# A change to a kernel

A Trainium2 kernel in Tile for eight cores. Each change is traced through the code before it is run; then its result is given, and at the end why.

## The inputs

From the reference program:

~~~python
kernel_name = 'mk_sandwich_d1_jaxref_r4_c40fd2'
_drawn_inputs = setup_float32
def setup_float32(seed: int=0):
    np.random.seed(seed)
    _w = jnp.asarray
    def _L0_attn_setup():
        import jax, jax.numpy as jnp
        import numpy as np
        D, E, N, D_DELTA, D_CONV = (512, 1024, 16, 128, 4)
        B_SZ, L = (1, 512)
        EPS = 1e-05
        def _silu(x):
            return x * jax.nn.sigmoid(x)
        key = jax.random.key(0)
        ks = jax.random.split(key, 16)
        s = lambda k, shape, scale: jax.random.normal(k, shape, dtype=jnp.float32) * scale
        return {'resid': s(ks[0], (B_SZ, L, D), 1.0), 'norm_w': jnp.ones((D,), jnp.float32), 'W_skip': s(ks[1], (D, E), D ** (-0.5)), 'W_in': s(ks[2], (D, E), D ** (-0.5)), 'conv_w': s(ks[3], (D_CONV, 1, E), D_CONV ** (-0.5)), 'conv_b': s(ks[4], (E,), 0.02), 'W_delta_1': s(ks[5], (E, D_DELTA), E ** (-0.5)), 'W_delta_2': s(ks[6], (D_DELTA, E), D_DELTA ** (-0.5)), 'b_delta_2': s(ks[7], (E,), 0.02), 'W_B': s(ks[8], (E, N), E ** (-0.5)), 'W_C': s(ks[9], (E, N), E ** (-0.5)), 'A_log': s(ks[10], (E, N), 0.5), 'W_D': jnp.ones((E,), jnp.float32), 'W_out': s(ks[11], (E, D), E ** (-0.5))}
    _L0_attn_in = _L0_attn_setup()
    def _L0_ffn_setup():
        import jax, jax.numpy as jnp
        import numpy as np
        TOP_K = 8
        key = jax.random.key(0)
        k1, k2, k3 = jax.random.split(key, 3)
        B, S, H, E = (4, 1024, 512, 64)
        hidden_states = jax.random.normal(k1, (B, S, H), dtype=jnp.float32)
        router_weight = jax.random.normal(k2, (E, H), dtype=jnp.float32)
        router_bias = jnp.zeros((E,), dtype=jnp.float32)
        expert_bias = jax.random.normal(k3, (E, H), dtype=jnp.float32) * 0.1
        return {'hidden_states': hidden_states, 'router_weight': router_weight, 'router_bias': router_bias, 'expert_bias': expert_bias}
    _L0_ffn_in = _L0_ffn_setup()
    _d = {'L0_attn_resid': _L0_attn_in['resid'], 'L0_attn_norm_w': _L0_attn_in['norm_w'], 'L0_attn_W_skip': _L0_attn_in['W_skip'], 'L0_attn_W_in': _L0_attn_in['W_in'], 'L0_attn_conv_w': _L0_attn_in['conv_w'], 'L0_attn_conv_b': _L0_attn_in['conv_b'], 'L0_attn_W_delta_1': _L0_attn_in['W_delta_1'], 'L0_attn_W_delta_2': _L0_attn_in['W_delta_2'], 'L0_attn_b_delta_2': _L0_attn_in['b_delta_2'], 'L0_attn_W_B': _L0_attn_in['W_B'], 'L0_attn_W_C': _L0_attn_in['W_C'], 'L0_attn_A_log': _L0_attn_in['A_log'], 'L0_attn_W_D': _L0_attn_in['W_D'], 'L0_attn_W_out': _L0_attn_in['W_out'], 'L0_ffn_router_weight': _L0_ffn_in['router_weight'], 'L0_ffn_router_bias': _L0_ffn_in['router_bias'], 'L0_ffn_expert_bias': _L0_ffn_in['expert_bias']}
    _x0 = _d['L0_attn_resid']
    _d['L0_attn_resid'] = jax.random.normal(jax.random.fold_in(jax.random.key(0), 1), (2, 2048, 512), dtype=_x0.dtype)
    del _x0
    return _d
def setup_float32(seed=0):
    import zlib
    import numpy as np
    out = dict(_drawn_inputs(seed))
    spreads = {'L0_attn_norm_w': (1.0, 0.2), 'L0_attn_W_D': (1.0, 0.2), 'L0_ffn_router_bias': (0.0, 2.0)}
    factors = {'L0_attn_conv_b': 5.701, 'L0_attn_b_delta_2': 22.238}
    for name, (base, spread) in spreads.items():
        noise = np.random.default_rng([zlib.crc32(name.encode()), seed]).standard_normal(out[name].shape)
        drawn = base * np.exp(spread * noise) if base else spread * noise
        out[name] = jnp.asarray(drawn.astype(out[name].dtype))
    for name, factor in factors.items():
        out[name] = (out[name] * factor).astype(out[name].dtype)
    return out
def setup_inputs():
    return {k: jnp.asarray(v).astype(jnp.bfloat16) for k, v in setup_float32(0).items()}
~~~

## The kernel

This version passes the check below.

~~~python
from contextlib import ExitStack
import numpy as np
import concourse.bass as bass
from concourse import mybir
BF = mybir.dt.bfloat16
F32 = mybir.dt.float32
ACT = mybir.ActivationFunctionType
OP = mybir.AluOpType
AX = mybir.AxisListType
GROUPS = [list(range(8))]
EPS = 1e-5
def input_shard_spec():
    all8 = ("core_a", "core_b", "hbm")
    return {
        "L0_attn_resid": ("core_a", None, None),
        "L0_attn_W_delta_2": (None, all8),
        "L0_attn_b_delta_2": (all8,),
        "L0_attn_A_log": (all8, None),
        "L0_attn_W_D": (all8,),
    }
def kernel(tc, ins, outs):
    nc = tc.nc
    resid = ins["L0_attn_resid"]
    out = outs[0]
    NCH = 4
    with ExitStack() as es:
        cst = es.enter_context(tc.sbuf_pool(name="cst", bufs=1))
        wk = es.enter_context(tc.sbuf_pool(name="wk", bufs=2))
        pg = es.enter_context(tc.psum_pool(name="pg", bufs=1))
        def psum(shape, dt=F32, tag="ps", bufs=2):
            return pg.tile(shape, dt, name=tag, tag=tag, bufs=bufs)
        ones = cst.tile([128, 512], BF, name="ones")
        nc.vector.memset(ones[:], 1.0)
        xh = cst.tile([16, 512], BF, name="xh")
        nc.gpsimd.memset(xh[:], 0.0)
        rows = cst.tile([64, 128], BF, name="rows")
        nc.gpsimd.memset(rows[:], 0.0)
        j = nc.sync.partition_id() % 4
        xa = cst.tile([128, NCH, 512], BF, name="xa")
        rv = resid[0].rearrange("(c r) d -> r c d", c=NCH)
        nc.sync.dma_start(out=xa[:, 0, :], in_=rv[bass.ds(j * 128, 128), 0, :])
        nc.sync.dma_start(out=xh[0:3, :], in_=resid[0, bass.ds(j * 125 + (j // 2) * 3 + (j // 3) * 3, 3), :])
        hv = resid[0, 509 : 509 + 1536, :].rearrange("(c r) d -> r c d", c=3)
        for c in range(3):
            nc.sync.dma_start(out=xh[3 + 3 * c : 6 + 3 * c, :], in_=hv[bass.ds(j * 128, 3), c, :])
        mtab = nc.inline_tensor(np.array([[0.0], [1.0], [1.0], [1.0]], dtype=np.float32), name="halomask")
        mask = cst.tile([128, 1], F32, name="mask")
        nc.sync.dma_start(out=mask[:], in_=mtab[bass.ds(j, 1), :].to_broadcast([128, 1]))
        win = cst.tile([128, 4, 1024], BF, name="win")
        wsk = cst.tile([128, 4, 1024], BF, name="wsk")
        wd1 = cst.tile([128, 8, 128], BF, name="wd1")
        wbc = cst.tile([128, 8, 32], BF, name="wbc")
        wd2 = cst.tile([128, 128], BF, name="wd2")
        alog = cst.tile([128, 16], BF, name="alog")
        wout = cst.tile([128, 8, 512], BF, name="wout")
        rw = cst.tile([64, 512], BF, name="rw")
        rb = cst.tile([128, 64], BF, name="rb")
        eb = cst.tile([64, 512], BF, name="eb")
        cbr = cst.tile([128, 1024], BF, name="cbr")
        nc.vector.memset(cbr[:], 0.0)
        nc.scalar.dma_start(out=rows[0:32, :], in_=ins["L0_attn_conv_w"].rearrange("k o (e p) -> (k o e) p", p=128))
        nc.scalar.dma_start(out=rows[32:36, :], in_=ins["L0_attn_norm_w"].rearrange("(k p) -> k p", p=128))
        for h in range(2):
            nc.scalar.dma_start(out=win[:, 2 * h : 2 * h + 2, :], in_=ins["L0_attn_W_in"].rearrange("(k p) e -> p k e", p=128)[:, 2 * h : 2 * h + 2, :])
        nc.gpsimd.dma_start(out=alog[:], in_=ins["L0_attn_A_log"][:, :])
        nc.gpsimd.dma_start(out=rows[44:45, :], in_=ins["L0_attn_b_delta_2"][None, :])
        nc.gpsimd.dma_start(out=rows[45:46, :], in_=ins["L0_attn_W_D"][None, :])
        nc.sync.dma_start(out=wd1[:], in_=ins["L0_attn_W_delta_1"].rearrange("(k p) e -> p k e", p=128))
        nc.sync.dma_start(out=cbr[0:1, :], in_=ins["L0_attn_conv_b"][None, :])
        nc.sync.dma_start(out=xa[:, 1:NCH, :], in_=rv[bass.ds(j * 128, 128), 1:NCH, :])
        nc.sync.dma_start(out=wbc[:, :, 0:16], in_=ins["L0_attn_W_B"].rearrange("(k p) e -> p k e", p=128))
        nc.sync.dma_start(out=wbc[:, :, 16:32], in_=ins["L0_attn_W_C"].rearrange("(k p) e -> p k e", p=128))
        nc.sync.dma_start(out=wd2[:], in_=ins["L0_attn_W_delta_2"][:, :])
        nc.sync.dma_start(out=wsk[:], in_=ins["L0_attn_W_skip"].rearrange("(k p) e -> p k e", p=128))
        nc.sync.dma_start(out=wout[:], in_=ins["L0_attn_W_out"].rearrange("(k p) e -> p k e", p=128))
        nc.sync.dma_start(out=rw[:], in_=ins["L0_ffn_router_weight"][:, :])
        nc.sync.dma_start(out=rb[:], in_=ins["L0_ffn_router_bias"][None, :].to_broadcast([128, 64]))
        nc.sync.dma_start(out=eb[:], in_=ins["L0_ffn_expert_bias"][:, :])
        ET = mybir.EngineType
        es.enter_context(tc.manual_schedule(engines={ET.PE, ET.Activation, ET.DVE, ET.Pool}))
        def warm(n):
            w = psum([128, 512], tag="tp", bufs=1)
            for _ in range(n):
                nc.tensor.matmul(w[:], ones[:, 0:128], ones[:], start=True, stop=True)
        warm(18)
        ident = cst.tile([128, 128], BF, name="ident")
        nc.gpsimd.affine_select(out=ident[:], in_=ones[:, 0:128], pattern=[[-1, 128]], compare_op=OP.is_equal, fill=0.0, base=0, channel_multiplier=1)
        mhalf = cst.tile([128, 2], F32, name="mhalf")
        nc.vector.memset(mhalf[:], -0.5)
        halves = cst.tile([128, 128], BF, name="halves")
        nc.vector.memset(halves[:], 0.5)
        cols = cst.tile([128, 64], F32, name="cols")
        colsb = cst.tile([128, 64], BF, name="colsb")
        cdiag = cst.tile([128, 33, 128], BF, name="cdiag")
        def columns():
            rp = psum([128, 64], BF)
            nc.tensor.transpose(rp[:], rows[:], ident[0:64, 0:64])
            nc.vector.tensor_copy(cols[:], rp[:])
            nc.vector.tensor_scalar(colsb[:], rp[:], 0.5, None, OP.mult)
        def conv_diags():
            cd = cdiag[:, 0:32, :].rearrange("p (k e) f -> p k e f", k=4)
            cb = colsb[:, 0:32].rearrange("p (k e) -> p k e", k=4)
            for h in range(2):
                nc.gpsimd.affine_select(
                    out=cd[:, :, 4 * h : 4 * h + 4, :], in_=cb[:, :, 4 * h : 4 * h + 4, None].to_broadcast([128, 4, 4, 128]),
                    pattern=[[0, 4], [0, 4], [-1, 128]], compare_op=OP.is_equal, fill=0.0, base=0, channel_multiplier=1)
            nc.gpsimd.affine_select(
                out=cdiag[:, 32, :], in_=cols[:, 45:46].to_broadcast([128, 128]),
                pattern=[[-1, 128]], compare_op=OP.is_equal, fill=0.0, base=0, channel_multiplier=1)
        negA = cst.tile([128, 16], F32, name="negA")
        dummy = cst.tile([128, 2], F32, name="dummy")
        def table(f):
            nc.scalar.activation(dummy[:, 0:1], ones[:, 0:1], f)
        def rsqrt_(dst, src, P):
            nc.gpsimd.tensor_tensor(dst, src, mhalf[:P, 0 : src.shape[1]], OP.pow)
        def stats(src, P, tag):
            st = wk.tile([128, 6], F32, name="st" + tag)
            mv = wk.tile([128, 2], F32, name="mv" + tag, bufs=NCH)
            nc.vector.bn_stats(st[:P], src)
            nc.vector.bn_aggr(mv[:P], st[:P])
            return mv
        def front_norm(src, P, tag):
            mv = stats(src, P, tag)
            t = wk.tile([128, 2], F32, name="t" + tag)
            nc.vector.tensor_scalar(t[:P, 0:1], mv[:P, 1:2], 1.0 + EPS, EPS * EPS, OP.mult, OP.add)
            nc.vector.tensor_scalar(t[:P, 1:2], mv[:P, 1:2], EPS, None, OP.add)
            r = wk.tile([128, 2], F32, name="r" + tag, bufs=NCH)
            rsqrt_(r[:P], t[:P], P)
            yield
            xn = wk.tile([128, 512], BF, name="xn" + tag, bufs=3 if P == 128 else 1)
            nc.vector.tensor_scalar(xn[:P], src, mv[:P, 0:1], r[:P, 0:1], OP.subtract, OP.mult)
            yield xn, mv, r
        xT = cst.tile([128, 4, NCH, 131], BF, name="xT")
        sk = cst.tile([128, 8, NCH, 128], BF, name="sk")
        xl = cst.tile([128, NCH, 512], BF, name="xl")
        xns = {}
        def norm_src(c):
            return (xh[:], 16, "h") if c == "h" else (xa[:, c, :], 128, "f")
        def norm_stats(cs):
            gs = [front_norm(*norm_src(c)) for c in cs]
            for g in gs:
                next(g)
            for c, g in zip(cs, gs):
                xns[c] = next(g)
        def norm_T(c):
            xn, mv, r = xns[c]
            tp = psum([128, 4, 128], BF)
            for k in range(4):
                nc.tensor.transpose(tp[:, k, :], xn[:, k * 128 : k * 128 + 128], ident[:])
            nc.vector.tensor_tensor(xT[:, :, c, 3:131], tp[:], cols[:, 32:36, None].to_broadcast([128, 4, 128]), OP.mult)
        def norm_xl(c):
            xn, mv, r = xns[c]
            nc.gpsimd.tensor_scalar(xl[:, c, :], xa[:, c, :], mv[:, 0:1], r[:, 1:2], OP.subtract, OP.mult)
        def halo_T():
            xnh = xns["h"][0]
            hp = psum([128, 4, 16], BF)
            for k in range(4):
                nc.tensor.transpose(hp[:, k, :], xnh[0:16, k * 128 : k * 128 + 128], ident[0:16, 0:16])
            nc.vector.tensor_tensor(
                xT[:, :, :, 0:3], hp[:, :, 0:12].rearrange("p k (c t) -> p k c t", c=4),
                cols[:, 32:36, None, None].to_broadcast([128, 4, 4, 3]), OP.mult)
            nc.vector.tensor_scalar(xT[:, :, 0, 0:3], xT[:, :, 0, 0:3], mask[:, 0:1], None, OP.mult)
        Xs, Gs = {}, {}
        def XG(c):
            return Xs[c], Gs[c]
        fr = {}
        def front_in(c, g, tag="ps", bufs=2):
            if g == 0:
                fr[c] = wk.tile([128, 8, 131], BF, name="xin", bufs=1)
            xin = fr[c]
            g0 = 3 * g
            gn = min(3, 8 - g0)
            ip = psum([128, 3, 131], tag=tag, bufs=bufs)
            for e in range(gn):
                for k in range(4):
                    nc.tensor.matmul(ip[:, e], win[:, k, (g0 + e) * 128 : (g0 + e) * 128 + 128], xT[:, k, c, :], start=(k == 0), stop=(k == 3))
            yield
            nc.scalar.activation(xin[:, g0 : g0 + gn], ip[:, 0:gn], ACT.Copy)
            yield
        def front_conv(c, g, silu, tag="ps", bufs=2):
            if g == 0:
                fr[c] = (fr[c], wk.tile([128, 8, 128], BF, name="xs", bufs=2))
            xin, xs = fr[c]
            cp = psum([128, 4, 128], tag=tag, bufs=bufs)
            for e in range(4):
                et = 4 * g + e
                nc.tensor.matmul(cp[:, e], cbr[:, et * 128 : et * 128 + 128], halves[:], start=True, stop=False)
                for k in range(4):
                    nc.tensor.matmul(cp[:, e], cdiag[:, k * 8 + et, :], xin[:, et, k : k + 128], start=False, stop=(k == 3))
            yield
            o = xs[:, 4 * g : 4 * g + 4]
            if silu:
                nc.scalar.activation(o, cp[:], ACT.Silu, scale=2.0)
                yield
            else:
                th = wk.tile([128, 4, 128], F32, name="tanh", bufs=1)
                nc.scalar.activation(th[:], cp[:], ACT.Tanh)
                yield True
                nc.vector.scalar_tensor_tensor(o, th[:], 1.0, cp[:], OP.add, OP.mult)
        def front_proj(c, tag="ps", bufs=2):
            xs = fr[c][1]
            G = wk.tile([128, 160], BF, name="G", bufs=2)
            dp = psum([128, 160], tag=tag, bufs=bufs)
            for et in range(8):
                nc.tensor.matmul(dp[:, 0:128], wd1[:, et, :], xs[:, et, :], start=(et == 0), stop=(et == 7))
            for et in range(8):
                nc.tensor.matmul(dp[:, 128:160], xs[:, et, :], wbc[:, et, :], start=(et == 0), stop=(et == 7))
            yield
            nc.scalar.activation(G[:], dp[:], ACT.Copy)
            fr[c] = (xs, G)
            yield
        def exchange(c):
            xs, G = fr[c]
            X = wk.tile([128, 8, 128], BF, name="X", bufs=3)
            GA = wk.tile([128, 8, 160], BF, name="GA", bufs=3)
            with tc.collective(replica_groups=GROUPS, shared_outs=[X[:], GA[:]], sems=2) as cc:
                i1 = cc.remote_dma_broadcast_einops(GA[:], G[:], remote_sem=cc.sems[1], repeat="R P F -> S P R F")
                i0 = cc.remote_dma_broadcast_einops(X[:], xs[:], remote_sem=cc.sems[0], rearrange="R P S F -> S P R F")
                cc.wait_inc(cc.sems[1], i1, acquire=[GA[:]])
                cc.wait_inc(cc.sems[0], i0, acquire=[X[:]])
            Xs[c], Gs[c] = X, GA
        def skip(c, g):
            sp = psum([128, 4, 128])
            for e in range(4):
                et = 4 * g + e
                for k in range(4):
                    nc.tensor.matmul(sp[:, e], wsk[:, k, et * 128 : et * 128 + 128], xT[:, k, c, 3:131], start=(k == 0), stop=(k == 3))
            yield
            th = wk.tile([128, 4, 128], F32, name="tanh", bufs=1)
            nc.scalar.activation(th[:], sp[:], ACT.Tanh, scale=0.5)
            yield True
            nc.vector.scalar_tensor_tensor(sk[:, 4 * g : 4 * g + 4, c, :], th[:], 1.0, sp[:], OP.add, OP.mult)
        pos = ""
        def goto(p, times=1):
            for _ in range(times):
                yield
                while pos != p:
                    yield
        held = 0
        def slots(p, n=1):
            while held + n > 2:
                yield from goto(p)
        def hold(n):
            nonlocal held
            held += n
        def in_step(*groups):
            for g in groups:
                yield from goto("P")
                yield from slots("P")
                next(g)
                dve = next(g)
                if dve:
                    hold(1)
                    yield from goto("D", 2)
                    hold(-1)
                for _ in g:
                    pass
        def in_pairs(g0, g1):
            for g in (g0, g1):
                yield from goto("P")
                yield from slots("P")
                next(g)
                next(g)
                hold(1)
            for g, n in ((g0, 2), (g1, 1)):
                yield from goto("D", n)
                for _ in g:
                    pass
                hold(-1)
        def at_once(*groups):
            for g in groups:
                for _ in g:
                    pass
        KD, KC = 5, 5
        DB, DC = {}, {}
        def diag(q, which):
            c, p = divmod(q, 8)
            _, GA = XG(c)
            D = wk.tile([128, 2, 8, 128], BF, name="D" + "BC"[which], bufs=(KD, KC)[which])
            o = 128 + 16 * which + 2 * p
            for i in range(2):
                nc.gpsimd.affine_select(
                    out=D[:, i], in_=GA[:, :, o + i : o + i + 1].to_broadcast([128, 8, 128]),
                    pattern=[[0, 8], [-1, 128]], compare_op=OP.is_equal, fill=0.0, base=0, channel_multiplier=1)
            (DB, DC)[which][q] = D
        state = cst.tile([128, 16, 2], F32, name="state")
        pre = {}
        late = False
        active = []
        def scan_pre(c):
            nonlocal late
            X, GA = XG(c)
            d = wk.tile([128, 2, 512], F32, name="d")
            head = c == 0
            if not head:
                yield from goto("P")
                yield from slots("P", 2)
                hold(2)
            dps = []
            for b in range(2):
                dps.append(psum([128, 4, 128]))
                nc.tensor.matmul(dps[b][:], wd2[:], GA[:, 4 * b : 4 * b + 4, 0:128], start=True, stop=True)
            if not head:
                yield from goto("F")
                hold(-2)
            for b in range(2):
                nc.scalar.activation(d[:, b, :].rearrange("p (r f) -> p r f", r=4), dps[b][:], ACT.Softplus, bias=cols[:, 44:45])
            late = not head
            dxT = wk.tile([128, 8, 128], BF, name="dxT")
            pre[c] = (d, dxT)
            if head:
                st_a(0)
                st_a(1)
                st_a(2)
            else:
                yield from goto("D", 2 if c == 1 else 1)
            dx = wk.tile([128, 8, 128], BF, name="dx", bufs=1)
            eng = nc.vector if c < 2 else nc.gpsimd
            for b in range(2):
                eng.tensor_tensor(dx[:, 4 * b : 4 * b + 4], d[:, b, :].rearrange("p (r f) -> p r f", r=4), X[:, 4 * b : 4 * b + 4, :], OP.mult)
            g = scan_pre_T(c, dx, dxT)
            if head:
                run(g)
            else:
                active.append(g)
        def scan_pre_T(c, dx, dxT):
            head = c == 0
            if not head:
                yield from goto("P", 1 if c < 2 else 4)
            for b in range(2):
                yield from slots("EP"[b == 0])
                tp = psum([128, 4, 128], BF)
                for r in range(4):
                    nc.tensor.transpose(tp[:, r, :], dx[:, 4 * b + r, :], ident[:])
                if head:
                    nc.vector.tensor_copy(dxT[:, 4 * b : 4 * b + 4], tp[:])
                else:
                    nc.scalar.activation(dxT[:, 4 * b : 4 * b + 4], tp[:], ACT.Copy)
                if b == 0 and not head:
                    yield from goto("E")
        NS = NCH * 16
        As, Bs, Hs, HTs = {}, {}, {}, {}
        def st_a(s):
            if s >= NS:
                return
            c, n = divmod(s, 16)
            d = pre[c][0]
            a = wk.tile([128, 2, 512], F32, name="a", bufs=4)
            nc.scalar.activation(a[:].rearrange("p b f -> p (b f)"), d[:].rearrange("p b f -> p (b f)"), ACT.Exp, scale=negA[:, n : n + 1])
            As[s] = a
        def st_b(s, b):
            if s >= NS:
                return
            c, n = divmod(s, 16)
            dxT = pre[c][1]
            D = DB[s // 2]
            bp = psum([128, 4, 128], tag="bp", bufs=3)
            for r in range(4):
                nc.tensor.matmul(bp[:, r, :], dxT[:, 4 * b + r, :], D[:, s % 2, 4 * b + r, :], start=True, stop=True)
            Bs[s, b] = bp
        def st_scan(s, b):
            c, n = divmod(s, 16)
            if s % 2 == 0 and b == 0:
                Hs[s // 2] = wk.tile([128, 2, 2, 512], BF, name="h", bufs=3)
            h = Hs[s // 2]
            init = 0.0 if c == 0 else state[:, n, b : b + 1]
            nc.vector.tensor_tensor_scan(h[:, s % 2, b, :], As[s][:, b, :], Bs.pop((s, b))[:].rearrange("p r f -> p (r f)"), init, OP.mult, OP.add)
            if s % 2 == 0 and b == 0 and s:
                carry(s // 2 - 1)
        def carry(q):
            c, p = divmod(q, 8)
            if c + 1 < NCH:
                nc.vector.tensor_copy(state[:, 2 * p : 2 * p + 2, :], Hs[q][:, :, :, 511])
        def st_t(s, bs=(0, 1)):
            h = Hs[s // 2]
            n = len(bs)
            tp = psum([128, 8, 128], BF, tag="tp", bufs=1)
            hT = wk.tile([128, 8, 128], BF, name="hT", bufs=3)
            lo, hi = 4 * bs[0], 4 * bs[-1] + 4
            for r in range(lo, hi):
                nc.tensor.transpose(tp[:, r, :], h[:, s % 2, r // 4, (r % 4) * 128 : (r % 4) * 128 + 128], ident[:])
            yield
            nc.scalar.activation(hT[:, lo:hi], tp[:, lo:hi], ACT.Copy)
            HTs[s] = hT
        yps, Ys = {}, {}
        def st_y(s, bs=(0, 1)):
            if s < 0:
                return
            c, n = divmod(s, 16)
            X, _ = XG(c)
            if n == 0:
                yps[c] = [psum([128, 512], tag=f"yp{b}", bufs=1) for b in range(2)]
                for b in range(2):
                    nc.tensor.matmul(yps[c][b][:].rearrange("p (r f) -> p r f", r=4), cdiag[:, 32, :], X[:, 4 * b : 4 * b + 4, :], start=True, stop=False)
            yp = yps[c]
            hT = HTs.pop(s)
            D = DC[s // 2]
            for r in range(4 * bs[0], 4 * bs[-1] + 4):
                nc.tensor.matmul(yp[r // 4][:, (r % 4) * 128 : (r % 4) * 128 + 128], hT[:, r, :], D[:, s % 2, r, :], start=False, stop=(n == 15 and r % 4 == 3))
        def y_out(c):
            yp = yps[c]
            ysb = wk.tile([128, 8, 128], BF, name="ysb", bufs=1)
            for b in range(2):
                o = ysb[:, 4 * b : 4 * b + 4].rearrange("p r f -> p (r f)")
                if c + 1 < NCH or b == 0:
                    nc.scalar.activation(o, yp[b][:], ACT.Copy, scale=0.5)
                else:
                    nc.vector.tensor_scalar(o, yp[b][:], 0.5, None, OP.mult)
            Y = wk.tile([128, 8, 128], BF, name="Y")
            with tc.collective(replica_groups=GROUPS, shared_outs=[Y[:]], sems=1) as cc:
                inc = cc.remote_dma_broadcast_einops(Y[:], ysb[:], remote_sem=cc.sems[0], rearrange="R P S F -> S P R F")
                cc.wait_inc(cc.sems[0], inc, acquire=[Y[:]])
            Ys[c] = Y
        rwT = cst.tile([128, 4, 64], BF, name="rwT")
        def ffn_weights():
            for i, t in enumerate((rw, eb)):
                yield from goto("P")
                t2 = wk.tile([128, 512], BF, name="x1", bufs=1)
                m = wk.tile([64, 1], F32, name="wm")
                nc.scalar.activation(t2[0:64, :], t[:], ACT.Copy, scale=-1.0 / 512, accum_out=m[:])
                nc.gpsimd.tensor_scalar(t[:], t[:], m[:], None, OP.add)
            yield from goto("P", 3)
            yield from slots("P")
            rwp = psum([128, 4, 64], BF)
            for k in range(4):
                nc.tensor.transpose(rwp[:, k, :], rw[:, k * 128 : k * 128 + 128], ident[0:64, 0:64])
            nc.scalar.activation(rwT[:], rwp[:], ACT.Copy)
        def small(name):
            return wk.tile([128, 1], F32, name=name)
        def out_gather(O, halves):
            w = 512 // halves
            with tc.collective(replica_groups=GROUPS, shared_outs=[O], sems=halves) as cc:
                x2 = yield
                incs = []
                for h in range(halves):
                    incs.append(cc.remote_dma_broadcast_einops(
                        O[:, :, h * w : h * w + w], x2[:, h * w : h * w + w], remote_sem=cc.sems[h], repeat="R P F -> S P R F"))
                    if h + 1 < halves:
                        yield
                for h in range(halves):
                    cc.wait_inc(cc.sems[h], incs[h], acquire=[O[:, :, h * w : h * w + w]])
            yield
        def out_store(c, O, hs, engines):
            for cs in hs:
                for b in range(2):
                    engines[b].dma_start(
                        out=out[b, c * 512 : c * 512 + 512, cs].rearrange("(r p) d -> p r d", p=128),
                        in_=O[:, 4 * b : 4 * b + 4, cs])
        def out_all(c, x2):
            O = wk.tile([128, 8, 512], BF, name="O", bufs=1)
            g = out_gather(O[:], 1)
            next(g)
            g.send(x2)
            out_store(c, O[:], [slice(0, 512)], (nc.sync, nc.sync))
        x2s = {}
        epst = cst.tile([128, 1], F32, name="epst")
        nc.gpsimd.memset(epst[:], EPS)
        def rstd(dst, var, name, fast):
            t = small("t" + name)
            if fast:
                nc.scalar.activation(t[:], var, ACT.Sqrt, bias=epst[:])
                nc.vector.reciprocal(dst, t[:])
            else:
                nc.gpsimd.tensor_scalar(t[:], var, EPS, None, OP.add)
                rsqrt_(dst, t[:], 128)
        def back(c):
            last = c == NCH - 1
            halves = [slice(0, 256), slice(256, 512)] if last else [slice(0, 512)]
            if last:
                O = win[:].rearrange("p k (a f) -> p (k a) f", f=512)
                gather = out_gather(O, 2)
                next(gather)
            ys = wk.tile([128, 8, 128], BF, name="ys", bufs=1)
            for h in range(2):
                nc.vector.tensor_tensor(ys[:, 4 * h : 4 * h + 4], Ys[c][:, 4 * h : 4 * h + 4], sk[:, 4 * h : 4 * h + 4, c, :], OP.mult)
            yield "P"
            while held > 1:
                yield "P"
            hold(1)
            ops = [psum([128, cs.stop - cs.start]) for cs in halves]
            for op, cs in zip(ops, halves):
                nc.tensor.matmul(op[:], ident[:], xl[:, c, cs], start=True, stop=False)
                for et in range(8):
                    if et == 4 and not last:
                        yield "P"
                    nc.tensor.matmul(op[:], ys[:, et, :], wout[:, et, cs], start=False, stop=(et == 7))
            yield "D"
            yield "D"
            st1 = wk.tile([128, 2, 6], F32, name="st1")
            mv1 = wk.tile([128, 2], F32, name="mv1")
            for h, op in enumerate(ops):
                nc.vector.bn_stats(st1[:, h], op[:])
            nc.vector.bn_aggr(mv1[:], st1[:, 0 : len(halves)])
            r1 = small("r1")
            rstd(r1[:], mv1[:, 1:2], "1", last)
            if last:
                table(ACT.Exp)
            yield "D"
            if c < 2:
                yield "D"
            x1 = wk.tile([128, 512], BF, name="x1", bufs=1)
            for op, cs in zip(ops, halves):
                nc.vector.scalar_tensor_tensor(x1[:, cs], op[:], r1[:], xa[:, c, cs], OP.mult, OP.add)
            hold(-1)
            mv2 = stats(x1[:], 128, "l2")
            r2 = small("r2")
            rstd(r2[:], mv2[:, 1:2], "2", False)
            f = wk.tile([128, 512], BF, name="f", bufs=1)
            k1 = small("k1")
            x1k = wk.tile([128, 512], F32, name="x1k", bufs=1)
            def side():
                eng = nc.vector if last else nc.gpsimd
                eng.tensor_scalar(f[:], x1[:], mv2[:, 0:1], r2[:], OP.subtract, OP.mult)
                nc.gpsimd.tensor_tensor(k1[:], mv1[:, 0:1], r1[:], OP.mult)
                eng.tensor_scalar(x1k[:], x1[:], k1[:], None, OP.subtract)
            if not last:
                side()
            yield "P"
            while held > 1:
                yield "P"
            tp = psum([128, 4, 128], BF)
            for k in range(4):
                nc.tensor.transpose(tp[:, k, :], x1[:, k * 128 : k * 128 + 128], ident[:])
            x1T = wk.tile([128, 4, 128], BF, name="x1T", bufs=1)
            nc.scalar.activation(x1T[:], tp[:], ACT.Copy)
            yield "E"
            while held > 1:
                yield "E"
            hold(1)
            lp = psum([128, 64])
            for k in range(4):
                nc.tensor.matmul(lp[:], x1T[:, k, :], rwT[:, k, :], start=(k == 0), stop=(k == 3))
            yield "D"
            if c < 2:
                yield "D"
            l = wk.tile([128, 64], F32, name="l")
            nc.vector.scalar_tensor_tensor(l[:], lp[:], r2[:], rb[:], OP.mult, OP.add)
            hold(-1)
            m8 = wk.tile([128, 8], F32, name="m8")
            nc.vector.max(m8[:], l[:])
            nm = small("nm")
            nc.vector.tensor_scalar(nm[:], m8[:, 0:1], -1.0, None, OP.mult)
            rep = wk.tile([128, 64], F32, name="rep")
            nc.vector.match_replace(rep[:], m8[:], l[:], -3.0e38)
            yield "P"
            ex = wk.tile([128, 64], F32, name="ex")
            sm = small("sm")
            nc.scalar.activation(ex[:], l[:], ACT.Exp, bias=nm[:], accum_out=sm[:])
            epsm = small("epsm")
            nc.gpsimd.tensor_scalar(epsm[:], sm[:], sm[:], EPS, OP.mult, OP.mult)
            yield "D"
            yield "D"
            if c < 2:
                yield "D"
                yield "D"
            w = wk.tile([128, 64], BF, name="w")
            s8 = small("s8")
            nc.vector.scalar_tensor_tensor(w[:], rep[:], -1.0e38, ex[:], OP.is_lt, OP.mult, accum_out=s8[:])
            if last:
                side()
            yield "P"
            while held > 1:
                yield "P"
            wp = psum([64, 128], BF)
            nc.tensor.transpose(wp[:], w[:], ident[:])
            wT = wk.tile([64, 128], BF, name="wT")
            nc.scalar.activation(wT[:], wp[:], ACT.Copy)
            if last:
                table(ACT.Sqrt)
            yield "E"
            while held > 1:
                yield "E"
            hold(1)
            bps = [psum([128, cs.stop - cs.start]) for cs in halves]
            for bp, cs in zip(bps, halves):
                nc.tensor.matmul(bp[:], wT[:], eb[:, cs], start=True, stop=True)
            yield "D"
            if c < 2:
                yield "D"
            o2 = wk.tile([128, 512], F32, name="o2", bufs=1)
            r3 = small("r3")
            t3 = small("t3")
            for bp, cs in zip(bps, halves):
                nc.vector.scalar_tensor_tensor(o2[:, cs], f[:, cs], s8[:], bp[:], OP.mult, OP.add)
            hold(-1)
            if last:
                sq = wk.tile([128, 4, 128], BF, name="x1T", bufs=1)[:].rearrange("p k f -> p (k f)")
                q = [small("q0"), small("q1")]
                for h, cs in enumerate(halves):
                    nc.scalar.activation(sq[:, cs], o2[:, cs], ACT.Square, accum_out=q[h][:])
                nc.vector.tensor_scalar(t3[:], q[0][:], 1.0 / 512, epsm[:], OP.mult, OP.add)
                sd = small("sd")
                nc.scalar.activation(sd[:], q[1][:], ACT.Sqrt, bias=t3[:], scale=1.0 / 512)
                nc.vector.reciprocal(r3[:], sd[:])
            else:
                mv3 = stats(o2[:], 128, "l3")
                nc.gpsimd.tensor_tensor(t3[:], mv3[:, 1:2], epsm[:], OP.add)
                rsqrt_(r3[:], t3[:], 128)
            yield "D"
            if c < 2:
                yield "D"
            x2 = wk.tile([128, 512], BF, name="x2")
            for h, cs in enumerate(halves):
                nc.vector.scalar_tensor_tensor(x2[:, cs], o2[:, cs], r3[:], x1k[:, cs], OP.mult, OP.add)
                if last:
                    gather.send(x2) if h == 0 else next(gather)
            if last:
                out_store(c, O, halves, (nc.sync, nc.scalar))
            elif c == NCH - 2:
                x2s[c] = x2
            else:
                out_all(c, x2)
        def run(g):
            for _ in g:
                pass
        nc.scalar.activation(negA[:], alog[:], ACT.Exp)
        table(ACT.Silu)
        norm_stats([0, "h"])
        columns()
        norm_T(0)
        warm(5)
        halo_T()
        nc.vector.tensor_scalar(negA[:], negA[:], -1.0, None, OP.mult)
        conv_diags()
        norm_stats([1, 2, 3])
        at_once(*(front_in(0, g, "bp", 3) for g in range(3)))
        at_once(*(front_conv(0, g, True, "bp", 3) for g in range(2)))
        norm_T(1)
        at_once(front_proj(0, "bp", 3))
        table(ACT.Softplus)
        exchange(0)
        at_once(front_in(1, 0))
        for c in range(2, NCH):
            norm_T(c)
        nd, ndc, upto = 0, 0, 8
        def diags(s, most=99):
            nonlocal nd, ndc
            while most:
                most -= 1
                okd = nd < upto and 2 * (nd - KD) + 2 <= s
                okc = ndc < upto and 2 * (ndc - KC) + 4 <= s
                if okd and (nd - 1 <= ndc or not okc):
                    diag(nd, 0)
                    nd += 1
                elif okc:
                    diag(ndc, 1)
                    ndc += 1
                else:
                    return
        diags(0, 4)
        at_once(front_in(1, 1), front_in(1, 2))
        run(scan_pre(0))
        st_b(0, 0)
        st_b(0, 1)
        st_b(1, 0)
        diags(0)
        now = 0
        def until(s):
            while now < s:
                yield
        def front(c):
            nonlocal upto
            pair = in_pairs if c < 3 else in_step
            yield from pair(front_conv(c, 0, False), front_conv(c, 1, False))
            yield from in_step(front_proj(c))
            exchange(c)
            upto = 8 * (c + 1)
        def background():
            yield from front(1)
            yield from in_step(front_in(2, 0))
            yield from scan_pre(1)
            yield from in_step(front_in(2, 1), front_in(2, 2))
            yield from in_pairs(skip(0, 0), skip(0, 1))
            yield from front(2)
            yield from until(21)
            yield from scan_pre(2)
            yield from in_step(skip(1, 0), skip(1, 1))
            yield from in_step(*(front_in(3, g) for g in range(3)))
            yield from front(3)
            yield from until(37)
            yield from scan_pre(3)
            yield from in_step(skip(2, 0), skip(2, 1), skip(3, 0), skip(3, 1))
        def placed(g):
            for p in g:
                yield from goto(p)
        def from_place(p, g):
            while pos != p:
                yield
            yield from g
        active.append(background())
        def hop(p):
            nonlocal pos
            pos = p
            for g in list(active):
                if next(g, StopIteration) is StopIteration:
                    active.remove(g)
        for s in range(NS):
            c, n = divmod(s, 16)
            now = s
            if n == 13:
                norm_xl(c)
            if s == 12:
                active.append(ffn_weights())
            if not late:
                st_a(s + 3)
            st_scan(s, 0)
            st_b(s + 1, 1)
            st_y(s - 2)
            if c and n == 1:
                y_out(c - 1)
            hop("P")
            if s == NS - 1:
                run(st_t(s, (0,)))
            st_scan(s, 1)
            if c >= 1 and n == 3:
                active.append(from_place("D", placed(back(c - 1))))
            hop("D")
            st_b(s + 2, 0)
            if s < NS - 1:
                t = st_t(s)
                next(t)
                hop("E")
                run(t)
                if late:
                    st_a(s + 3)
                    late = False
                hop("F")
            diags(s + 1)
        while active:
            hop("P")
            hop("D")
            hop("E")
            hop("F")
        st_y(NS - 2)
        st_y(NS - 1, (0,))
        run(st_t(NS - 1, (1,)))
        st_y(NS - 1, (1,))
        y_out(NCH - 1)
        table(ACT.Sqrt)
        out_all(NCH - 2, x2s[NCH - 2])
        warm(9)
        run(back(NCH - 1))
~~~

## The check

Each version is built for the chip and then run in the instruction-level simulator with its race detector on. The run must end, and the outputs must be finite and agree with the reference within bounds. A version can fail by a data race, a semaphore race, a deadlock, NaN or inf, wrong values, a read of memory that it has not written, or a refusal by the build. The simulator fills memory that was never written with NaN and refuses most reads of bytes that still belong to an earlier tile. Tile gives a tile its slot at its first write; tiles of one tag take their slots in the order in which the code first writes them, while other ready work may be reordered; a deadlock over slots is found when the kernel is built. The race detector takes semaphore waits and drains, with what follows from them, as order. Queue order serves between TensorE's matmuls and transposes, except in the row-tile case below; on another engine it does not order a compute instruction's write after an earlier compute instruction's read, whatever the distance. It also counts as data races, when nothing orders them, two engines on one PSUM bank and 32-partition quadrant, reads included; two matmuls from different row tiles of one tiling mode into one bank and quadrant; and two Pool instructions in which different Q7 cores both read or both write the same 16 partitions, the cores being counted from each operand's start partition. A wait on an engine's compute instruction covers its earlier compute instructions. Most reads of SBUF or PSUM bytes last written under another tensor's name are refused, padding included.

## Change 1, to the kernel above

~~~diff
--- before.py
+++ after.py
@@ -150,7 +150,7 @@
             nc.vector.tensor_tensor(xT[:, :, c, 3:131], tp[:], cols[:, 32:36, None].to_broadcast([128, 4, 128]), OP.mult)
         def norm_xl(c):
             xn, mv, r = xns[c]
-            nc.gpsimd.tensor_scalar(xl[:, c, :], xa[:, c, :], mv[:, 0:1], r[:, 1:2], OP.subtract, OP.mult)
+            nc.vector.tensor_scalar(xl[:, c, :], xa[:, c, :], mv[:, 0:1], r[:, 1:2], OP.subtract, OP.mult)
         def halo_T():
             xnh = xns["h"][0]
             hp = psum([128, 4, 16], BF)
@@ -193,7 +193,7 @@
                 nc.scalar.activation(o, cp[:], ACT.Silu, scale=2.0)
                 yield
             else:
-                th = wk.tile([128, 4, 128], F32, name="tanh", bufs=1)
+                th = wk.tile([128, 4, 128], F32, name="tanh", bufs=2)
                 nc.scalar.activation(th[:], cp[:], ACT.Tanh)
                 yield True
                 nc.vector.scalar_tensor_tensor(o, th[:], 1.0, cp[:], OP.add, OP.mult)
@@ -226,7 +226,7 @@
                 for k in range(4):
                     nc.tensor.matmul(sp[:, e], wsk[:, k, et * 128 : et * 128 + 128], xT[:, k, c, 3:131], start=(k == 0), stop=(k == 3))
             yield
-            th = wk.tile([128, 4, 128], F32, name="tanh", bufs=1)
+            th = wk.tile([128, 4, 128], F32, name="tanh", bufs=2)
             nc.scalar.activation(th[:], sp[:], ACT.Tanh, scale=0.5)
             yield True
             nc.vector.scalar_tensor_tensor(sk[:, 4 * g : 4 * g + 4, c, :], th[:], 1.0, sp[:], OP.add, OP.mult)
@@ -236,6 +236,7 @@
                 yield
                 while pos != p:
                     yield
+        pre_next = False
         held = 0
         def slots(p, n=1):
             while held + n > 2:
@@ -243,35 +244,33 @@
         def hold(n):
             nonlocal held
             held += n
-        def in_step(*groups):
+        def in_step(*groups, wait=False):
+            tails = 0
+            def tail(g):
+                nonlocal tails
+                yield from goto("D", 2)
+                for _ in g:
+                    pass
+                hold(-1)
+                tails -= 1
             for g in groups:
                 yield from goto("P")
                 yield from slots("P")
                 next(g)
-                dve = next(g)
-                if dve:
+                if next(g):
                     hold(1)
-                    yield from goto("D", 2)
-                    hold(-1)
-                for _ in g:
-                    pass
-        def in_pairs(g0, g1):
-            for g in (g0, g1):
-                yield from goto("P")
-                yield from slots("P")
-                next(g)
-                next(g)
-                hold(1)
-            for g, n in ((g0, 2), (g1, 1)):
-                yield from goto("D", n)
-                for _ in g:
-                    pass
-                hold(-1)
+                    tails += 1
+                    active.append(tail(g))
+                else:
+                    for _ in g:
+                        pass
+            while wait and tails:
+                yield
         def at_once(*groups):
             for g in groups:
                 for _ in g:
                     pass
-        KD, KC = 5, 5
+        KD, KC = 6, 5
         DB, DC = {}, {}
         def diag(q, which):
             c, p = divmod(q, 8)
@@ -288,7 +287,7 @@
         late = False
         active = []
         def scan_pre(c):
-            nonlocal late
+            nonlocal late, pre_next
             X, GA = XG(c)
             d = wk.tile([128, 2, 512], F32, name="d")
             head = c == 0
@@ -296,6 +295,7 @@
                 yield from goto("P")
                 yield from slots("P", 2)
                 hold(2)
+                pre_next = False
             dps = []
             for b in range(2):
                 dps.append(psum([128, 4, 128]))
@@ -315,18 +315,20 @@
             else:
                 yield from goto("D", 2 if c == 1 else 1)
             dx = wk.tile([128, 8, 128], BF, name="dx", bufs=1)
-            eng = nc.vector if c < 2 else nc.gpsimd
+            eng = nc.gpsimd if c == 2 else nc.vector
             for b in range(2):
                 eng.tensor_tensor(dx[:, 4 * b : 4 * b + 4], d[:, b, :].rearrange("p (r f) -> p r f", r=4), X[:, 4 * b : 4 * b + 4, :], OP.mult)
             g = scan_pre_T(c, dx, dxT)
             if head:
                 run(g)
+            elif c < 2:
+                active.append(g)
             else:
-                active.append(g)
+                yield from g
         def scan_pre_T(c, dx, dxT):
             head = c == 0
             if not head:
-                yield from goto("P", 1 if c < 2 else 4)
+                yield from goto("P", 3 if c == 2 else 1)
             for b in range(2):
                 yield from slots("EP"[b == 0])
                 tp = psum([128, 4, 128], BF)
@@ -446,12 +448,15 @@
                     engines[b].dma_start(
                         out=out[b, c * 512 : c * 512 + 512, cs].rearrange("(r p) d -> p r d", p=128),
                         in_=O[:, 4 * b : 4 * b + 4, cs])
+        def as_out(w):
+            return w[:].rearrange("p k (a f) -> p (k a) f", f=512)
         def out_all(c, x2):
-            O = wk.tile([128, 8, 512], BF, name="O", bufs=1)
-            g = out_gather(O[:], 1)
+            assert win_done
+            O = as_out(win if c < NCH - 2 else wsk)
+            g = out_gather(O, 1)
             next(g)
             g.send(x2)
-            out_store(c, O[:], [slice(0, 512)], (nc.sync, nc.sync))
+            out_store(c, O, [slice(0, 512)], (nc.sync, nc.sync))
         x2s = {}
         epst = cst.tile([128, 1], F32, name="epst")
         nc.gpsimd.memset(epst[:], EPS)
@@ -467,14 +472,14 @@
             last = c == NCH - 1
             halves = [slice(0, 256), slice(256, 512)] if last else [slice(0, 512)]
             if last:
-                O = win[:].rearrange("p k (a f) -> p (k a) f", f=512)
+                O = as_out(win)
                 gather = out_gather(O, 2)
                 next(gather)
             ys = wk.tile([128, 8, 128], BF, name="ys", bufs=1)
             for h in range(2):
                 nc.vector.tensor_tensor(ys[:, 4 * h : 4 * h + 4], Ys[c][:, 4 * h : 4 * h + 4], sk[:, 4 * h : 4 * h + 4, c, :], OP.mult)
             yield "P"
-            while held > 1:
+            while held > 1 or pre_next:
                 yield "P"
             hold(1)
             ops = [psum([128, cs.stop - cs.start]) for cs in halves]
@@ -551,7 +556,6 @@
             yield "D"
             yield "D"
             if c < 2:
-                yield "D"
                 yield "D"
             w = wk.tile([128, 64], BF, name="w")
             s8 = small("s8")
@@ -653,29 +657,34 @@
         st_b(0, 0)
         st_b(0, 1)
         st_b(1, 0)
+        for c in range(NCH):
+            norm_xl(c)
         diags(0)
         now = 0
         def until(s):
             while now < s:
                 yield
         def front(c):
-            nonlocal upto
-            pair = in_pairs if c < 3 else in_step
-            yield from pair(front_conv(c, 0, False), front_conv(c, 1, False))
+            nonlocal upto, pre_next
+            yield from in_step(front_conv(c, 0, False), front_conv(c, 1, False), wait=True)
             yield from in_step(front_proj(c))
+            pre_next = True
             exchange(c)
             upto = 8 * (c + 1)
+        win_done = False
         def background():
+            nonlocal win_done
             yield from front(1)
             yield from in_step(front_in(2, 0))
             yield from scan_pre(1)
             yield from in_step(front_in(2, 1), front_in(2, 2))
-            yield from in_pairs(skip(0, 0), skip(0, 1))
+            yield from in_step(skip(0, 0), skip(0, 1), wait=True)
             yield from front(2)
             yield from until(21)
             yield from scan_pre(2)
-            yield from in_step(skip(1, 0), skip(1, 1))
+            yield from in_step(skip(1, 0), skip(1, 1), wait=True)
             yield from in_step(*(front_in(3, g) for g in range(3)))
+            win_done = True
             yield from front(3)
             yield from until(37)
             yield from scan_pre(3)
@@ -697,8 +706,6 @@
         for s in range(NS):
             c, n = divmod(s, 16)
             now = s
-            if n == 13:
-                norm_xl(c)
             if s == 12:
                 active.append(ffn_weights())
             if not late:
~~~

### Trace

1. Hunks in order.
   - `norm_xl`: gpsimd to vector; writes `xl`, reads `xa`, `mvf`, `rf`.
   - `tanh` tag: bufs 1 to 2, in `front_conv` and `skip`.
   - New flag `pre_next`. `in_step` hands its DVE halves to `tail` generators on `active`, with `wait=`. `in_pairs` is gone. `KD` goes from 5 to 6.
   - `scan_pre`: clears `pre_next`; `dx` for c=3 moves to DVE; for c≥2 the transposes run inline, after 3 P places (c=2) or 1 (c=3).
   - `out_all`: asserts `win_done`; gathers into `win` (c=0,1) or `wsk` (c=2) in place of tag `O`.
   - `back`: waits on `pre_next`; one `yield "D"` fewer for c<2.
   - All `norm_xl` calls move ahead of the loop. `front` and `background` use the new `in_step` and set `win_done`.

2. `norm_xl` early. Are its operands still live? `mvf` and `rf` have `bufs=NCH`=4, with one tile per chunk from `norm_stats([0,"h"])` and `norm_stats([1,2,3])`. The `xn` tile (3 slots) is not touched. `xl` is in `cst` and is written once. `tensor_scalar` with two fp32 `[128,1]` scalars is legal on VectorE; the Trainium skill (DVE scalar operands) asks that two pointer scalars share a dtype, and they do. Every operand starts at partition 0. Closed.

3. Space: `DB` grows by 2·8·128·2 = 4096 B, `tanh` by 2048 B, and `O` gives back 8192 B. The net is smaller.

4. `KD`=6. Diag nd reuses the slot of nd-6, last read by `st_b(2(nd-6)+1, 1)`, issued at step 2(nd-6). `2 * (nd - KD) + 2 <= s`, called as `diags(s + 1)`, first admits it at the end of step 2(nd-6)+1. Before the loop, nd stops at 6. The reader always comes first.

5. Timing of `tail`. `hop` iterates `list(active)`, so a tail appended at P of step s is first advanced at D of s, where `goto` only yields. It counts D of s+1 and finishes at D of s+2, one step later than the old `goto("D", 2)`. Its hold lasts until then, so `held` never passes 2. Since each live tanh tile owns a hold, two tanh slots suffice.

6. Run of `background`, chunks 1 and 2.
   - conv(1,0) at P1, conv(1,1) at P2; tails finish at D3 and D4. With `wait=True`, `front_proj` runs only at P5, after `xs` is fully written. `exchange(1)` is at step 5.
   - front_in(2,0) P6; `scan_pre(1)` P7 to F7, `dx` D9, transposes P10/E10. `st_b(16,0)` needs dxT at step 14. Closed.
   - front_in(2,1), (2,2) at P10, P11; skip(0,*) at P12, P13; tails D14, D15. conv(2,*) P16, P17; tails D18, D19. proj and `exchange(2)` P20.
   - `ffn_weights` meets held=2 at P17 and P18, and writes `rwT` at P19.

7. Can `pre_next` block anything for ever? back(0) starts at D19 and at P20 sees `pre_next`=True. `scan_pre(2)` passes `until(21)` at P21 and takes both slots at P22, since held is 0, clearing the flag. They are freed at F22. back(0) holds from P23. For c=2, `dx` is at D23 and the transposes at P26 and E26 with held=1, which `slots` admits. `st_a(32)` is at step 29 and `st_b(32,0)` at step 30. Closed.

8. Does `assert win_done` hold at out_all(0)?
   - skip(1,0) P27, skip(1,1) P28; tails D29, D30. front_in(3,0..2) run at P31, P32, P33, and the flag is set at P33.
   - back(0): x1 at D27. Its transposes find held=2 at P28 and P29 and go at P30; lp E30, l D32, ex P33, w D35.
   - conv(3,*) at P34, P35, with tails D36, D37, hold it off at P36. wT is at P37, bps E37, o2 D39, x2 and `out_all(0)` D41.
   The flag is set eight steps before the assert, and every PE read of `win` is issued before the gather.

9. back(1) starts at D35 and overlaps back(0). Does any `bufs=1` tile cross? back(1) takes its PSUM at P37 (held 1 to 2, `pre_next` False), finishes its matmuls at P38, does bn at D39 and x1 at D41, where `side()` writes `f` and `x1k`. back(0) reads `f` at D39 and `x1k` at D41. Both fall in hop D41, but back(0) stands earlier in `active`, so its read of `x1k` comes before the write for back(1). No inverted slot order.

10. Chunk 3.
    - proj finds held=2 at P38 and P39, runs at P40 with `exchange(3)` and sets `pre_next`. `scan_pre(3)` finds held=1 at P41, starts at P42 and frees at F42; `dx` on DVE D43; transposes P44/E44. `st_a(48)` is at step 45 and `st_b(48,0)` at 46. DB[24] is buildable from step 40, before its use at 46. The margin is two steps but sufficient.
    - `late` becomes True at F42, so the pending `st_a(46)` is issued after E43, exactly once.

11. The last `in_step` has no `wait`. skip(2,0) P45, skip(2,1) P46, tails D47, D48; skip(3,0) P48, skip(3,1) P49, tails D50, D51. back(2) reads `sk[..., 2, :]` at D51, after D48; back(3) runs after the loop. back(1): lp E43, l D45, w D48, wT P51, bps E51, o2 D53, x2 D55. back(2) takes its slot at P52, and writes `x1k` at D55, again behind back(1) in `active`. back(2) ends near D62. Closed.

12. PSUM `ps` has 2 slots. Every unheld allocation (`scan_pre_T`, wT, x1T, `rwT`, `front_in`, `front_proj`) is made with held ≤1, and its ACT copy is issued in the same hop. At E37 back(0) takes bps with held=1 after the conv(3,1) tail ended at D37. No PE write waits for a reader issued later than it on a blocked queue.

13. `win` and `wsk` as gather targets. `as_out` views [128,4,1024] as [128,8,512], the shape of the former `O`. `win` holds out_all(0) at D41, out_all(1) at D55, then the two halves of back(3). Could a peer's write land before the local store has read? Each gather goes through `tc.collective(... shared_outs=[O])`, the path back(3) uses on `win`, and Tile tracks the store's read of the same tile as a write-after-read dependency. `wsk` is last read by skip(3,1), issued at P49; `out_all(2)` comes after the loop. back(3) opens its gather on `win` only after out_all(2), on `wsk`. Reads use the same tensors' names, and the remote broadcast fills all 8 rows before `wait_inc` lets the stores run.

14. Python scoping: `pre_next` and `win_done` are bound in `kernel`, and `nonlocal` names them in `scan_pre`, `front` and `background`. `tails` is bound in `in_step`. `active` is bound before any call. No unbound name.

15. `dx` for c=3 on VectorE is the operation c<2 already does there (fp32 by bf16 into bf16, starts at partition 0). It waits on the Softplus issued at F42 and on X from step 40, both earlier. No cycle.

16. Weighing: no fault was met. The riskiest new access is the gather into `win` while front_in(3) may still read it; `win_done = True` at P33 against out_all(0) at D41, with Tile's dependency on those reads, closes it. Next is the `x1k` crossing at D41 and D55, closed by the order of `active`. The forecast is a pass, the residual risk being in the repeated collective on one tile and in the tight slot order.

Verdict before the run: it passes the check (chance of passing: 85 in 100).

### Result

The version passed the check.

## Why change 1 passed

A near version read memory that it had not written, or went out of bounds:

~~~text
concourse.bass_interp.WorkerFailure: Worker process crashed during simulation: 1 (exit code 1), 2 (exit code 1), 3 (exit code 1), 4 (exit code 1), 5 (exit code 1), 6 (exit code 1), 7 (exit code 1), 8 (exit code 1)
Worker 1 raised RuntimeError: Attempt to read data for sbuf tensor dxT_2796 (id: 330) accessed memory that's potentially conflicting with
- dxT_892 (line 309, id: 116)
(The other workers' errors are in this exception's `raised`, and on stderr.)
~~~

From that version to this one (the hunks that bear on the fault; 6 others are left out):

~~~diff
--- before.py
+++ after.py
@@ -244,33 +245,31 @@
             nonlocal held
             held += n
-        def in_step(*groups):
+        def in_step(*groups, wait=False):
+            tails = 0
+            def tail(g):
+                nonlocal tails
+                yield from goto("D", 2)
+                for _ in g:
+                    pass
+                hold(-1)
+                tails -= 1
             for g in groups:
                 yield from goto("P")
                 yield from slots("P")
                 next(g)
-                dve = next(g)
-                if dve:
+                if next(g):
                     hold(1)
-                    yield from goto("D", 3)
-                    hold(-1)
-                for _ in g:
-                    pass
-        def in_pairs(g0, g1):
-            for g in (g0, g1):
-                yield from goto("P")
-                yield from slots("P")
-                next(g)
-                next(g)
-                hold(1)
-            for g, n in ((g0, 2), (g1, 1)):
-                yield from goto("D", n)
-                for _ in g:
-                    pass
-                hold(-1)
+                    tails += 1
+                    active.append(tail(g))
+                else:
+                    for _ in g:
+                        pass
+            while wait and tails:
+                yield
         def at_once(*groups):
             for g in groups:
                 for _ in g:
                     pass
-        KD, KC = 5, 5
+        KD, KC = 6, 5
         DB, DC = {}, {}
         def diag(q, which):
@@ -297,4 +296,5 @@
                 yield from slots("P", 2)
                 hold(2)
+                pre_next = False
             dps = []
             for b in range(2):
@@ -316,5 +316,5 @@
                 yield from goto("D", 2 if c == 1 else 1)
             dx = wk.tile([128, 8, 128], BF, name="dx", bufs=1)
-            eng = nc.vector if c < 2 else nc.gpsimd
+            eng = nc.gpsimd if c == 2 else nc.vector
             for b in range(2):
                 eng.tensor_tensor(dx[:, 4 * b : 4 * b + 4], d[:, b, :].rearrange("p (r f) -> p r f", r=4), X[:, 4 * b : 4 * b + 4, :], OP.mult)
@@ -322,10 +322,12 @@
             if head:
                 run(g)
+            elif c < 2:
+                active.append(g)
             else:
-                active.append(g)
+                yield from g
         def scan_pre_T(c, dx, dxT):
             head = c == 0
             if not head:
-                yield from goto("P", 1 if c < 2 else 4)
+                yield from goto("P", 3 if c == 2 else 1)
             for b in range(2):
                 yield from slots("EP"[b == 0])
@@ -475,5 +480,5 @@
                 nc.vector.tensor_tensor(ys[:, 4 * h : 4 * h + 4], Ys[c][:, 4 * h : 4 * h + 4], sk[:, 4 * h : 4 * h + 4, c, :], OP.mult)
             yield "P"
-            while held > 1:
+            while held > 1 or pre_next:
                 yield "P"
             hold(1)
@@ -661,21 +666,24 @@
                 yield
         def front(c):
-            nonlocal upto
-            pair = in_pairs if c < 3 else in_step
-            yield from pair(front_conv(c, 0, False), front_conv(c, 1, False))
+            nonlocal upto, pre_next
+            yield from in_step(front_conv(c, 0, False), front_conv(c, 1, False), wait=True)
             yield from in_step(front_proj(c))
+            pre_next = True
             exchange(c)
             upto = 8 * (c + 1)
+        win_done = False
         def background():
+            nonlocal win_done
             yield from front(1)
             yield from in_step(front_in(2, 0))
             yield from scan_pre(1)
             yield from in_step(front_in(2, 1), front_in(2, 2))
-            yield from in_pairs(skip(0, 0), skip(0, 1))
+            yield from in_step(skip(0, 0), skip(0, 1), wait=True)
             yield from front(2)
             yield from until(21)
             yield from scan_pre(2)
-            yield from in_step(skip(1, 0), skip(1, 1))
+            yield from in_step(skip(1, 0), skip(1, 1), wait=True)
             yield from in_step(*(front_in(3, g) for g in range(3)))
+            win_done = True
             yield from front(3)
             yield from until(37)
~~~

The tightest place is chunk 3's `dxT`. The main loop issues `st_b(s + 2, 0)` by step number alone, so `st_b(48, 0)` reads `dxT` at step 46 after hop D, whether or not it is written. The engines are under `tc.manual_schedule`, so nothing moves the transposes ahead of it.

Here `front_proj(3)` runs at P40. The line `while held > 1 or pre_next:` makes a `back(c)` that has not yet taken its first PSUM slot wait behind the next `scan_pre`. It does so for back(0) and `scan_pre(2)`; for chunk 3 it stops nothing, since back(1) took its slot at P37, before the flag was set at P40, and gives it back at D41. So `scan_pre(3)` takes its two slots at P42. `dx` follows at D43, and `goto("P", 3 if c == 2 else 1)` puts the transposes and copies at P44 and E44, two steps early.

By hand count, the near version's serial `goto("D", 3)` delays conv(3,0) and conv(3,1) to P36 and P39 and the projection to P42. back(1) still holds a slot at P43, so `scan_pre(3)` starts at P44 and `dx` is at D45. Then `goto("P", 1 if c < 2 else 4)` gives P49 at the earliest, at least three steps after the read. By the same count the near version's chunk 2 has its halves at P30 and E30, in time for the reads in steps 30 and 31, so only chunk 3 is late. `wk` gives the tag two slots, so the message, a read of `dxT_2796` over `dxT_892`, fits chunk 3 in chunk 1's slot. The rule, that most reads of bytes still owned by an earlier tile are refused, is the check's. On a chip stale data would be multiplied (not run).

The trace in hindsight. The forecast was right. Step 10 decided it: transposes at P44/E44 against `st_b(48,0)` at step 46, the place where the near version broke. Step 7 did the same count for chunk 2 (P26/E26 against step 30). The recounted step numbers for `win_done` (P33), out_all(0) (D41), out_all(1) (D55) and the `x1k` crossings agree. The pass settles, for the simulator, the doubts left in step 16: the repeated gather into `win` and the slot order. Step 13 leaned in part on Tile's tracking of the gather target and on back(3)'s existing use of `win`.

To carry over. When a change moves work between hand-scheduled generators, count for every chunk the step at which a tile is written against the fixed step at which the main loop reads it, with slot waits included.
